# A change to a kernel

A Trainium2 kernel in raw Bass. Each change is traced through the code before it is run; then its result is given, and at the end why.

## The inputs

From the reference program:

~~~python
kernel_name = 'mk_macaron_d2_jaxref_r8_a1fea6'
~~~

The reference program's inputs, by name, type and shape:

~~~text
L0_attn_x: float32 [2, 1024, 128]
L0_attn_Wq: float32 [128, 128]
L0_attn_bq: float32 [128]
L0_attn_Wk: float32 [128, 128]
L0_attn_bk: float32 [128]
L0_attn_Wv: float32 [128, 1024]
L0_attn_bv: float32 [1024]
L0_attn_gamma: float32 [128]
L0_attn_beta: float32 [128]
L0_ffn_W_r: float32 [128, 128]
L0_ffn_W_k: float32 [128, 128]
L0_ffn_W_v: float32 [128, 128]
L0_ffn_mu_r: float32 [128]
L0_ffn_mu_k: float32 [128]
L1_attn_Wq: float32 [128, 128]
L1_attn_Wk: float32 [128, 128]
L1_attn_Wv: float32 [128, 128]
L1_attn_Wbeta: float32 [8, 128]
L1_attn_bbeta: float32 [8]
L1_attn_Walpha: float32 [8, 128]
L1_attn_balpha: float32 [8]
L1_attn_Wo: float32 [128, 128]
L1_attn_bo: float32 [128]
L1_ffn_Wr: float32 [128, 16]
L1_ffn_br: float32 [16]
L1_ffn_W1: float32 [16, 128, 128]
L1_ffn_b1: float32 [16, 128]
L1_ffn_g1: float32 [16, 128]
L1_ffn_be1: float32 [16, 128]
L1_ffn_W2: float32 [16, 128, 128]
L1_ffn_b2: float32 [16, 128]
~~~

## The kernel

This version passes the check below. Parts that the changes do not touch are left out, as marked.

~~~python
from contextlib import ExitStack
import concourse.bass as bass
from concourse import mybir
F32 = mybir.dt.float32
BF16 = mybir.dt.bfloat16
I32 = mybir.dt.int32
ACT = mybir.ActivationFunctionType
ALU = mybir.AluOpType
AX = mybir.AxisListType
P = 128
B, S = 2, 1024
NT = B * S // P
TB = NT // B
NH, DK = 8, 16
# ... lines 15 to 41 left out
def build(nc, A):
    with ExitStack() as ctx:
# ... lines 44 to 71 left out
        stat = sb("stat", [P, NT, 6])
# ... lines 73 to 75 left out
        ps = ctx.enter_context(nc.psum_tensor("ps", [P, 8, 512], F32))
# ... lines 77 to 126 left out
        s_b1 = sem("b1_parts_ready")
        s_b1row = sem("b1_rows_loaded")
        s_clean = sem("rows_cleared")
        s_get, s_ge = sem("g1_be1_turned"), sem("g1_be1_in")
        s_wv = sem("wv_loaded")
        s_wvs = sem("summed_wv_ready")
        class Steps:
            def __init__(self, eng, s):
                self.eng, self.s, self.n = eng, s, 0
            def mark(self, ins):
                ins.then_inc(self.s, 1)
                self.n += 1
                return self.n
            def step(self, ins):
                self.eng.wait_ge(self.s, self.mark(ins))
            def advance(self, chain):
                if chain.last:
                    self.eng.wait_ge(self.s, chain.last)
                chain.last = next(chain.steps, None)
                return chain.last is None
# ... lines 147 to 152 stand in the diff
        def keep_clock(pe, bank, n):
            for _ in range(n):
                pe.matmul(ps[:, bank, :], zerob[:, 0:P], zerob[:, :], start=True, stop=True)
        def bc(ap, shape):
            return ap.to_broadcast(shape)
        class Norm:
            stat = sem("norm_stats")
            xl_v, xl_a = sem("norm_xl_by_vector"), sem("norm_xl_by_scalar")
            tp = sem("norm_turned")
            xt_v, xt_a = sem("norm_xt_by_vector"), sem("norm_xt_by_scalar")
            def __init__(self, first, stride=1):
                self.first, self.stride = first, stride
            def before(self, half):
                return self.first + self.stride * half
        rstd = small[:, 0, 0:NT]
        nmr = small[:, 1, 0:NT]
        mean = small[:, 2, 0:NT]
        def rsqrt(vs, out, v, n, at=12, ti=0):
            y, t, hv = small[:, at, 0:n], small[:, at + 1, 0:n], small[:, at + 2, 0:n]
            yield vs.mark(nc.vector.tensor_scalar(smalli[:, ti, 0:n], v.bitcast(I32), 1, None, ALU.logical_shift_right))
# ... lines 173 to 179 left out
        def norm_vector_stats(dve, vs, n, half, double):
            lo, hi = TB * half, TB * (half + 1)
            for t in range(lo, hi):
                ins = nc.vector.bn_stats(stat[:, t, :], x[:, t, :])
                if t % 2 and t < hi - 1:
                    yield 0
            yield vs.mark(ins)
            me, mo = stat[:, lo:hi, 1], stat[:, lo:hi, 4]
            ve, vo = stat[:, lo:hi, 2], stat[:, lo:hi, 5]
            d, d2, v, v4 = (small[:, i, 0:TB] for i in (4, 5, 6, 7))
            nc.vector.tensor_tensor(d, me, mo, ALU.subtract)
            nc.vector.tensor_tensor(v, ve, vo, ALU.add)
            yield vs.mark(nc.vector.tensor_tensor(mean[:, lo:hi], me, mo, ALU.add))
            nc.vector.tensor_scalar(mean[:, lo:hi], mean[:, lo:hi], 0.5, None, ALU.mult)
            yield vs.mark(nc.vector.tensor_tensor(d2, d, d, ALU.mult))
            yield vs.mark(nc.vector.scalar_tensor_tensor(out=v4, in0=v, scalar=4.0 / P, in1=d2, op0=ALU.mult, op1=ALU.add))
            yield vs.mark(nc.vector.tensor_scalar(v, v4, 0.25, EPS, ALU.mult, ALU.add))
            r = rstd[:, lo:hi]
            yield from rsqrt(vs, r, v, TB)
            if double:
                u, r2 = small[:, 8, 0:TB], small[:, 9, 0:TB]
                yield vs.mark(nc.vector.tensor_tensor(d2, r, r, ALU.mult))
                yield vs.mark(nc.vector.scalar_tensor_tensor(out=u, in0=v4, scalar=0.25, in1=d2, op0=ALU.mult, op1=ALU.mult))
                yield vs.mark(nc.vector.tensor_scalar(u, u, EPS, None, ALU.add))
                yield from rsqrt(vs, r2, u, TB)
                yield vs.mark(nc.vector.tensor_tensor(r, r, r2, ALU.mult))
            nc.vector.scalar_tensor_tensor(out=nmr[:, lo:hi], in0=mean[:, lo:hi], scalar=-1.0, in1=r,
                                           op0=ALU.mult, op1=ALU.mult).then_inc(n.stat, 1)
            for t in range(lo, hi, 2):
                ins = nc.vector.tensor_scalar(xl[:, t, :], x[:, t, :], mean[:, t:t + 1], rstd[:, t:t + 1],
                                              ALU.subtract, ALU.mult)
                if t < hi - 2:
                    yield 0
            ins.then_inc(n.xl_v, 1)
        def norm_scalar_apply(act, n, half):
            act.wait_ge(n.stat, n.before(half) + 1)
# ... lines 216 to 219 left out
        def norm_tensor(pe, n, half):
            pe.wait_ge(n.xl_v, n.before(half) + 1)
            pe.wait_ge(n.xl_a, n.before(half) + 1)
            for g in range(2):
                if n.before(half):
                    pe.wait_ge(n.xt_a if g == 0 else n.xt_v, n.before(half))
                for j in range(4):
                    ins = pe.transpose(ps[:, 6 + g, j * P:(j + 1) * P], xl[:, TB * half + 4 * g + j, :], cc("ident"))
                ins.then_inc(n.tp, 1)
        def xt_out(half, g, permuted):
            if permuted:
                v = xt[:, half, PAD:PAD + S].rearrange("c (j r) -> c j r", j=8)[:, :, 64 * g:64 * g + 64]
                return v
            return xt[:, half, PAD + 512 * g:PAD + 512 * (g + 1)]
        def norm_xt_in(g, permuted):
            if permuted:
                return ps[:, 6 + g, :].rearrange("c (r j) -> c j r", j=8)
            return ps[:, 6 + g, :]
        def norm_scalar_xt(act, n, half, permuted=False, affine=False):
            act.wait_ge(n.tp, 2 * n.before(half) + 1)
            if affine:
                ins = nc.scalar.activation(xt_out(half, 0, permuted), norm_xt_in(0, permuted), ACT.Identity,
                                           bias=wc("beta"), scale=wc("gamma"))
# ... lines 243 to 248 stand in the diff
                ins = nc.vector.tensor_scalar(xt_out(half, 1, permuted), norm_xt_in(1, permuted), wc("gamma"),
                                              wc("beta"), ALU.mult, ALU.add)
            else:
                ins = nc.vector.tensor_copy(xt_out(half, 1, permuted), norm_xt_in(1, permuted))
            ins.then_inc(n.xt_v, 1)
        class Ffn:
            def __init__(self, f, places, k_banks, r_banks, v_banks):
                self.signals(f)
                self.banks = {"k": k_banks, "r": r_banks, "v": v_banks}
                self.xd, self.xr, self.xk = ([arena_f(places[b][i], S) for b in range(B)] for i in range(3))
                self.relu_, self.ka_, self.gate_, self.t_ = (
                    [arena_f(places[q // 2][i] + 512 * (q % 2), 512) for q in range(2 * B)] for i in range(3, 7))
            def bank(self, name, q):
                return ps[:, self.banks[name][q % 2], :]
            def signals(self, f):
                self.mixed = sem(f"f{f}_mixed")
                self.k, self.r, self.v = sem(f"f{f}_k"), sem(f"f{f}_r"), sem(f"f{f}_v")
                self.relu, self.ka = sem(f"f{f}_relu"), sem(f"f{f}_relu_squared")
                self.rs = sem(f"f{f}_gate")
                self.done = sem(f"f{f}_gated")
        def ffn_vector_mix(dve, vs, n, f, half):
            dve.wait_ge(n.xt_a, n.before(half) + 1)
            dve.wait_ge(n.xt_v, n.before(half) + 1)
# ... lines 272 to 371 left out
        turn_at = {o: i for i, (kind, o, k) in enumerate(ring) if kind == "turn"}
        last_mp = {o: i for i, (kind, o, k) in enumerate(ring) if kind == "mp" and k == 31}
# ... lines 374 to 381 left out
        def att_tensor_project(pe, n, half):
            pe.wait_ge(n.xt_a, n.before(half) + 1)
            pe.wait_ge(n.xt_v, n.before(half) + 1)
            if half == 0:
                pe.wait_ge(s_wvs, 2)
            for i, name in enumerate(("att_q", "att_k")):
# ... lines 388 to 399 left out
        def att_scalar_project(act, half, between=None):
            for i in range(2):
                u = 2 * half + i
                if i and between:
                    between()
# ... lines 405 to 410 left out
                nc.scalar.activation(a_parts[:, half, 3 * i, :], a_f[:, :], ACT.Copy).then_inc(a.p1, 1)
                act.wait_ge(a.r1, u + 1)
                nc.scalar.activation(a_parts[:, half, 3 * i + 1, :], a_r[:, :], ACT.Copy).then_inc(a.p2, 1)
        def att_vector_project(dve, half, between=None):
            for i in range(2):
                u = 2 * half + i
                if i and between:
                    between()
# ... lines 419 to 433 left out
        def att_sync_stack(sp, b, store, quads):
            def to_dram(i):
                for k, made in enumerate((a.p1, a.p2, a.p3)):
# ... lines 437 to 461 left out
        def att_tensor(pe, between):
            class done:
                ring = 0
            def ring_units(upto):
                while done.ring < upto:
# ... lines 467 to 514 left out
            for step in range(NSC // 4):
# ... lines 516 to 523 left out
                between(pe, step)
            values(NSC // 4 - 1)
            turn_out(NO - 1)
        def att_vector(dve, vs, between, in_last_octet):
# ... lines 528 to 534 left out
            def ring_units(upto):
                while done.ring < upto:
# ... lines 537 to 555 left out
                    between(dve, u)
# ... lines 557 to 585 left out
        def att_scalar(act, between):
            for i in range(2 * B):
                act.wait_ge(a.stored[i], 48)
            for n in range(NSC):
                o, step = n // 32, n // 4
                between(act, n)
                if n % 64 == 38:
# ... lines 593 to 595 left out
                    nc.scalar.activation(a_ot[:, 0:512], ps[:, 4, :], ACT.Copy).then_inc(a.ot_a, 1)
# ... lines 597 to 600 left out
            between(act, NSC)
# ... lines 602 to 613 left out
        def att_pool_set(pool):
# ... lines 615 to 620 left out
            pool.wait_ge(n1.stat, n1.before(1) + 1)
            nc.gpsimd.memset(a_ks[96:99, 1, :, :], 1.0).then_inc(a.onesk, 1)
        NTL = 2 * S // P + NE - 1
        NGR = (NTL + 3) // 4
        LEAD = 3
# ... lines 626 to 638 left out
        r_ohb = route_f(1324, 64).bitcast(BF16)
        r_e = [route_f(1388 + 32 * b, 4, TB) for b in range(B)]
        r_slot = [route_f(1452 + 16 * b, 2 * TB).bitcast(I32) for b in range(B)]
        r_tab = [route_f(1484 + 32 * b, 32).bitcast(I32) for b in range(B)]
        r_sel = [route_f(1548 + 64 * b, 2, 32) for b in range(B)]
        r_slotf = route_f(1676, 2 * TB)
        r_end = arena_f(19520, 32, NE)
        r_bias = arena_b(20032, 2, 3, P)
        r_tix = [route_f(1692 + b, 1).bitcast(I32) for b in range(B)]
        r_te = route_f(1694, NE)
        r_tc = route_f(1710, 1)
        t_xg = arena_f(0, B, NGR, 4, P)
        t_y = arena_f(8192, 4, 4, P)
        t_yg = arena_f(10240, B, 2, TB, P)
        t_xt = arena_f(14336, 2, 512)
        t_z = arena_f(15360, 4, 4, P)
        t_a = arena_f(17408, 2, 512)
        t_sq = arena_f(18432, 2, 4, P)
        t_ss = arena_f(19456, 2, 8)
        t_rs = arena_f(19472, 2, 8)
# ... lines 659 to 665 stand in the diff
            base, slot, tab = sem("e_bases"), sem("e_slots"), sem("e_tile_table")
            turned, pick = sem("e_bases_turned"), sem("e_tile_one_hot")
            tix = sem("e_tile_experts")
            got, rows_got = [sem(f"e_bias_rows{b}") for b in range(B)], [sem(f"e_bias_rows_in{b}") for b in range(B)]
            gs, gsel = sem("e_scales_summed"), sem("e_scales_in")
            rows_sent = [sem(f"e_rows_sent{b}") for b in range(B)]
            added = sem("e_x_added")
            def __init__(self, i, b, n):
                self.i, self.b, self.n = i, b, n
                self.sent, self.bias, self.brow = self.rows_sent[b], self.got[b], self.rows_got[b]
                self.turn = i // B + 1
                self.all_sent = 16 * 2 * TB * (i // B + 1)
        class t:
            xg = [sem(f"t_rows_loaded{g}") for g in range(NGR)]
            xt, xtc = sem("t_rows_turned"), sem("t_rows_in")
            h, sq, sqr = sem("t_hidden"), sem("t_squared"), sem("t_squares_summed")
            z, zt, ac = sem("t_normed"), sem("t_normed_turned"), sem("t_gelu")
            y, yc = sem("t_out"), sem("t_out_copied")
            ys = [sem(f"t_out_stored{k}") for k in range(4)]
            yg = [sem(f"t_out_gathered{k}") for k in range(4)]
        def tiles_in(g):
            return min(4, NTL - 4 * (g % NGR))
        def moe_tensor_logits(pe, m):
            n, b = m.n, m.b
            pe.wait_ge(n.xt_a, n.before(b) + 1)
            pe.wait_ge(n.xt_v, n.before(b) + 1)
            for k in range(TB):
                ins = pe.matmul(ps[:, LOGIT_BANKS[b], k * NE:(k + 1) * NE], xt[:, b, PAD + k * P:PAD + (k + 1) * P],
                                wc("router"), start=True, stop=True)
            ins.then_inc(m.logits, 1)
        def moe_tensor_count(pe, m):
            bank = COUNT_BANKS[m.b]
# ... lines 698 to 701 left out
        def moe_tensor_turn_bases(pe, m):
            bank = COUNT_BANKS[m.b]
            pe.wait_ge(m.base, m.i + 1)
            pe.transpose(ps[0:NE, bank, 2 * P:3 * P], r_base[:, 0:NE], cc("ident"))
            pe.transpose(ps[0:NE, bank, 3 * P:4 * P], r_base[:, 1:1 + NE], cc("ident")).then_inc(m.turned, 1)
        def moe_tensor_scales(pe, m):
            bank = LOGIT_BANKS[m.b]
            pe.wait_ge(m.pick, m.i + 1)
            pe.wait_ge(s_ge, 1)
            for k in range(2):
                ins = pe.matmul(ps[:, bank, 256 + 32 * k:288 + 32 * k], ge[:, k, :], r_hot[0:NE, 0, :],
                                start=True, stop=True)
            ins.then_inc(m.gs, 1)
        def moe_vector_gap(dve, vs, m):
            b = m.b
            lg, hit, l2 = r_lg, r_t, r_l2
            m1, m2, d, r = (r_e[b][:, i, :] for i in range(4))
            full = [P, TB, NE]
            dve.wait_ge(m.logits, m.i + 1)
            yield vs.mark(nc.vector.tensor_tensor(lg, ps[:, LOGIT_BANKS[b], 0:TB * NE].rearrange("p (t e) -> p t e", e=NE),
                                                  bc(rc("br").unsqueeze(1), full), ALU.add))
            rank = bc(cc("rank").unsqueeze(1), full)
            src = lg
            for mx, oh in ((m1, r_oh[b][:, 0]), (m2, r_oh[b][:, 1])):
                yield vs.mark(nc.vector.tensor_reduce(mx, src, AX.X, ALU.max))
                yield vs.mark(nc.vector.tensor_tensor(hit, src, bc(mx.unsqueeze(2), full), ALU.is_equal))
                yield vs.mark(nc.vector.tensor_tensor(hit, hit, rank, ALU.mult))
                yield vs.mark(nc.vector.tensor_reduce(r, hit, AX.X, ALU.max))
                yield vs.mark(nc.vector.tensor_tensor(oh, hit, bc(r.unsqueeze(2), full), ALU.is_equal))
                if src is lg:
                    yield vs.mark(nc.vector.scalar_tensor_tensor(out=l2, in0=oh, scalar=-3.0e38, in1=lg, op0=ALU.mult,
                                                                 op1=ALU.add))
                src = l2
            nc.vector.tensor_tensor(d, m1, m2, ALU.subtract).then_inc(m.gap, 1)
            nc.vector.tensor_tensor(r_ohb.rearrange("p (e t) -> p t e", e=NE), r_oh[b][:, 0], r_oh[b][:, 1],
                                    ALU.add).then_inc(m.hot, 1)
        def moe_vector_slots(dve, vs, m):
            b = m.b
            bank = COUNT_BANKS[b]
            ends, before = r_run[:, 15:8 + P:8], r_run[:, 7:P:8]
# ... lines 742 to 744 left out
            yield vs.mark(nc.vector.scalar_tensor_tensor(out=r_n, in0=ends, scalar=P - 1.0, in1=before, op0=ALU.add,
# ... lines 746 to 748 left out
            yield vs.mark(nc.vector.scalar_tensor_tensor(out=r_off, in0=r_base[:, 0:NE], scalar=-1.0, in1=before,
# ... lines 750 to 782 left out
        def moe_scalar_scales(act, m):
            act.wait_ge(m.gs, m.i + 1)
            nc.scalar.activation(r_sel[m.b].rearrange("p a b -> p (a b)"), ps[:, LOGIT_BANKS[m.b], 256:320], ACT.Copy)\
                .then_inc(m.gsel, 1)
        def moe_pool_send(pool, m):
            n, b = m.n, m.b
            pool.wait_ge(n.xl_a, n.before(b) + 1)
            pool.wait_ge(n.xl_v, n.before(b) + 1)
# ... lines 791 to 821 left out
            b, u = m.b, NGR * m.i + g
            if g == 0:
                sp.wait_ge(m.sent, m.all_sent)
            if u >= NGR:
                sp.wait_ge(t.xt, u - NGR + 1)
            k = tiles_in(g)
            sp.dma_start(t_xg[:, b, g, 0:k, :],
                         rows_in[b].rearrange("(j p) c -> p j c", p=P)[:, 4 * g:4 * g + k, :]).then_inc(t.xg[g], 16)
        def moe_sync_bias(sp, m):
            sp.wait_ge(m.bias, 16 * m.turn)
            for i in range(3):
                sp.dma_start(brow[8 * i:8 * i + 8, m.b, :, :, :], r_bias[0:32, :, i, :]).then_inc(m.brow, 16)
        def moe_scalar_store(act, m, g):
            b, u = m.b, NGR * m.i + g
            act.wait_ge(t.yc, u + 1)
            k = tiles_in(g)
            act.dma_start(rows_out[b].rearrange("(j p) c -> p j c", p=P)[:, 4 * g:4 * g + k, :],
                          t_y[:, u % 4, 0:k, :]).then_inc(t.ys[u % 4], 16)
        def moe_sync(sp, pair):
            for m in pair:
# ... lines 842 to 848 stand in the diff
            def turn_in(u):
                m, g = pair[(u - u0) // NGR], (u - u0) % NGR
                pe.wait_ge(t.xg[g], 16 * (m.i + 1))
                if u >= u0 + 2:
                    pe.wait_ge(t.xtc, u - 1)
                for j in range(tiles_in(g)):
                    ins = pe.transpose(ps[:, TURN_IN_BANKS[u % 2], j * P:(j + 1) * P], t_xg[:, m.b, g, j, :], cc("ident"))
                ins.then_inc(t.xt, 1)
            def hidden(u):
                m, g = pair[(u - u0) // NGR], (u - u0) % NGR
                k = tiles_in(g)
                if g == 0:
                    pe.wait_ge(m.tab, m.i + 1)
                    pe.wait_ge(m.brow, 48 * m.turn)
                regs = [pe.alloc_register(f"e{u}_{j}") for j in range(4)]
                pe.load(regs, r_tab[m.b][0:1, 4 * g:4 * g + 4])
                at = [pe.snap(r, min_val=0, max_val=(NE - 1) * P) for r in regs]
                where[u] = regs, at
                pe.wait_ge(t.xtc, u + 1)
                if u >= u0 + 4:
                    pe.wait_ge(t.z, u - 3)
                bank = HIDDEN_BANKS[u % 4]
                pe.matmul(ps[:, bank, :], pick[:, g, :], brow[:, m.b, :, 0, :], start=True, stop=False)
                for j in range(k):
                    ins = pe.matmul(ps[:, bank, j * P:(j + 1) * P], t_xt[:, u % 2, j * P:(j + 1) * P],
                                    w1[:, :, :].rearrange("c e f -> c (e f)")[:, bass.ds(at[j], P)], start=False, stop=(j == k - 1))
                ins.then_inc(t.h, 1)
            def turn(u):
                g = (u - u0) % NGR
                pe.wait_ge(t.z, u + 1)
                for j in range(tiles_in(g)):
                    ins = pe.transpose(ps[:, TURN_BANK, j * P:(j + 1) * P], t_z[:, u % 4, j, :], cc("ident"))
                ins.then_inc(t.zt, 1)
            def out(u):
                m, g = pair[(u - u0) // NGR], (u - u0) % NGR
                k = tiles_in(g)
                pe.wait_ge(t.ac, u + 1)
                if u >= u0 + 1:
                    pe.wait_ge(t.yc, u)
                regs, at = where.pop(u)
                pe.matmul(ps[:, OUT_BANK, :], pick[:, g, :], brow[:, m.b, :, 1, :], start=True, stop=False)
                for j in range(k):
                    ins = pe.matmul(ps[:, OUT_BANK, j * P:(j + 1) * P], t_a[:, u % 2, j * P:(j + 1) * P],
                                    w2[:, :, :].rearrange("c e f -> c (e f)")[:, bass.ds(at[j], P)], start=False, stop=(j == k - 1))
# ... lines 893 to 906 stand in the diff
                    turn_in(u + LEAD + 1)
# ... lines 908 to 914 stand in the diff
                k = tiles_in(u)
                act.wait_ge(t.xt, u + 1)
                if u >= u0 + 2:
                    act.wait_ge(t.h, u - 1)
                nc.scalar.activation(t_xt[:, u % 2, 0:P * k], ps[:, TURN_IN_BANKS[u % 2], 0:P * k], ACT.Copy).then_inc(t.xtc, 1)
            def squares(u):
                k = tiles_in(u)
                act.wait_ge(t.h, u + 1)
                if u >= u0 + 2:
                    act.wait_ge(t.sqr, u - 1)
                nc.scalar.activation(t_sq[:, u % 2, 0:k, :], ps[:, HIDDEN_BANKS[u % 4], 0:P * k].rearrange("p (j f) -> p j f", f=P),
                                     ACT.Square).then_inc(t.sq, 1)
            def gelu(u):
                m, g = pair[(u - u0) // NGR], (u - u0) % NGR
                act.wait_ge(t.zt, u + 1)
                if u >= u0 + 2:
                    act.wait_ge(t.y, u - 1)
                for j in range(tiles_in(g)):
                    k = 4 * g + j
                    ins = nc.scalar.activation(t_a[:, u % 2, j * P:(j + 1) * P], ps[:, TURN_BANK, j * P:(j + 1) * P], ACT.Gelu,
                                               bias=r_sel[m.b][:, 1, k:k + 1], scale=r_sel[m.b][:, 0, k:k + 1])
                ins.then_inc(t.ac, 1)
            def out_in(u):
                k = tiles_in(u)
                act.wait_ge(t.y, u + 1)
                if u >= 4:
                    act.wait_ge(t.ys[u % 4], 16 * (u // 4))
                nc.scalar.activation(t_y[:, u % 4, 0:k, :], ps[:, OUT_BANK, 0:P * k].rearrange("p (j f) -> p j f", f=P), ACT.Copy)\
                    .then_inc(t.yc, 1)
            for u in range(u0, u0 + LEAD + 1):
# ... lines 945 to 950 stand in the diff
                gelu(u)
                if u > u0:
                    store(u - 1)
                if u + LEAD + 1 < last:
                    rows(u + LEAD + 1)
                if u + LEAD < last:
                    squares(u + LEAD)
                out_in(u)
            store(last - 1)
        def moe_vector_tiles(dve, vs, pair, behind):
            u0 = NGR * pair[0].i
            def summed(u):
                k = tiles_in(u)
                dve.wait_ge(t.sq, u + 1)
                nc.vector.tensor_reduce(t_ss[:, u // 2 % 2, 4 * (u % 2):4 * (u % 2) + k], t_sq[:, u % 2, 0:k, :], AX.X, ALU.add)\
                    .then_inc(t.sqr, 1)
            def rstds(u):
                k = 4 + tiles_in(u)
                v = t_ss[:, u // 2 % 2, 0:k]
                yield vs.mark(nc.vector.tensor_scalar(v, v, 1.0 / P, EPS, ALU.mult, ALU.add))
                yield from rsqrt(vs, t_rs[:, u // 2 % 2, 0:k], v, k, at=16, ti=1)
            def scaled(u):
                k = tiles_in(u)
                if u >= u0 + 4:
# ... lines 975 to 978 left out
            for u in range(u0, u0 + 2 * NGR, 2):
# ... lines 980 to 982 left out
                vs.finish(Chain(rstds(u + 1)))
                scaled(u)
                scaled(u + 1)
                behind(u - u0)
# ... lines 987 to 1019 left out
        l_vp = arena_f(28032, NT, NH, 2 * DK)
# ... lines 1021 to 1023 left out
        class l:
# ... lines 1025 to 1032 left out
            vp, o, oc = sem("l_values_spread"), sem("l_out"), sem("l_out_in")
            done, y, bo = sem("l_projected"), sem("l_x_added"), sem("l_bias_added")
        def lin_tensor(pe, n):
# ... lines 1036 to 1042 left out
            for b in range(B):
                if b:
                    keep_clock(pe, 5, 16)
                    norm_tensor(pe, n, 1)
                pe.wait_ge(n.xt_a, n.before(b) + 1)
                pe.wait_ge(n.xt_v, n.before(b) + 1)
# ... lines 1049 to 1088 left out
            keep_clock(pe, 4, 12)
            pe.wait_ge(l.te, 2)
            pe.wait_ge(l.ktc, 2)
            pe.wait_ge(l.vp, 3)
# ... lines 1093 to 1102 left out
            def values(t):
# ... lines 1104 to 1112 left out
                for par in range(2):
                    for i in range(4):
                        ins = pe.matmul(ps[32 * i:32 * i + 32, 4 + g % 2, at:at + P], l_vp[:, t, 2 * i + par, :],
# ... lines 1116 to 1140 left out
        def lin_scalar(act, n, after):
            def product_in(t):
                act.wait_ge(l.g, t + 1)
                nc.scalar.activation(l_g[:, t, :], ps[:, t % 4, 0:3 * P], ACT.Copy).then_inc(l.g_in, 1)
# ... lines 1145 to 1147 left out
            norm_scalar_xt(act, n, 1)
# ... lines 1149 to 1164 left out
            act.wait_ge(l.vp, 1)
            for par in range(2):
                nc.scalar.activation(
                    l_vp.rearrange("p t (i two) d -> p t i two d", two=2)[:, :, :, par, DK * par:DK * par + DK],
                    l_g[:, :, 2 * P:3 * P].rearrange("p t (i two d) -> p t i two d", two=2, d=DK)[:, :, :, par, :],
                    ACT.Copy).then_inc(l.vp, 1)
            def q_in(g):
                act.wait_ge(l.qt, g + 1)
                for m in range(4):
                    nc.scalar.activation(l_qm[:, m, 512 * g:512 * (g + 1)], ps[:, 2 + g % 2, :], ACT.Copy,
                                         scale=cc("quarter")[:, m:m + 1]).then_inc(l.qm, 1)
                nc.scalar.activation(l_qt[:, 512 * g:512 * (g + 1)], ps[:, 2 + g % 2, :], ACT.Copy).then_inc(l.qm, 1)
            def k_in(g):
                act.wait_ge(l.kt, g + 1)
                act.wait_ge(l.kv, g + 1)
                nc.scalar.activation(l_kt[:, 512 * g:512 * (g + 1)], ps[:, 6 + g % 2, :], ACT.Copy).then_inc(l.ktc, 1)
# ... lines 1181 to 1191 left out
            for g in range(4):
# ... lines 1193 to 1195 left out
                nc.scalar.activation(l_ot[:, 4 * g:4 * g + 4, :].rearrange("p a b -> p (a b)"), ps[:, 4 + g % 2, :],
                                     ACT.Copy).then_inc(l.oc, 1)
        def lin_rope(eng, src, t4, b, after, each=False):
# ... lines 1199 to 1211 left out
        def lin_vector(dve, vs, n, after):
# ... lines 1213 to 1215 left out
            vs.finish(Chain(norm_vector_stats(dve, vs, n, 1, False)))
            product_in(1)
            product_in(3)
            norm_vector_xt(dve, n, 1)
# ... lines 1220 to 1267 left out
            for t in range(NT):
                if t == 4:
                    states(1)
                for k in range(2):
# ... lines 1272 to 1277 left out
                    if t >= 11:
                        for _ in range(3):
                            vs.advance(stats)
                if t == 8:
                    lin_vector_add(dve, 0)
                if t == 10:
                    lin_vector_add(dve, 1)
                    dve.wait_ge(l.y, 2)
                    stats = Chain(norm_vector_stats(dve, vs, after, 0, False))
            vs.finish(stats)
# ... lines 1288 to 1295 left out
        def lin_pool(pool, n):
            pool.wait_ge(n.xl_a, n.before(1) + 1)
            pool.wait_ge(n.xl_v, n.before(1) + 1)
# ... lines 1299 to 1318 left out
        n2, f2 = Norm(4, 2), Ffn(2, [places((0, 4), (8192, 3)), places((20480, 7))], (6, 7), (6, 7), (6, 7))
        n3 = Norm(5, 2)
        n4 = Norm(8)
        n5 = Norm(10)
        m3 = [Moe(b, b, n3) for b in range(B)]
        m5 = [Moe(2 + b, b, n5) for b in range(B)]
        block = ctx.enter_context(nc.Block())
        @block.sync
        def _(sp):
# ... lines 1328 to 1352 left out
            for i, parts in enumerate((b1p, b2p)):
                sp.dma_start(bias_parts[:, i], parts[:, :, :]).then_inc(s_b1row, 16)
            moe_sync(sp, m3)
            moe_sync(sp, m5)
            out_view = A["out"].rearrange("(t p) d -> p t d", p=P)
            for q in range(8):
                sp.wait_ge(Moe.added, 4 * B + q + 1)
                sp.dma_start(out_view[:, 2 * q:2 * q + 2, :], x[:, 2 * q:2 * q + 2, :]).then_inc(s_out, 16)
            sp.wait_ge(s_out, 128)
        @block.gpsimd
        def _(pool):
            nc.gpsimd.memset(xt[:, :, 0:PAD], 0.0).then_inc(s_set, 1)
            nc.gpsimd.memset(zerob[:, :], 0.0).then_inc(s_set, 1)
            pool.wait_ge(s_w, 48)
            nc.gpsimd.tensor_copy(pick[:, :, :], bc(cc("pick")[0:24].unsqueeze(2), [24, 8, P])).then_inc(s_set, 1)
            nc.gpsimd.tensor_copy(identb[:, :], cc("ident")).then_inc(s_set, 1)
            nc.gpsimd.tensor_copy(onesb[:, :], cc("ones")).then_inc(s_set, 1)
            nc.gpsimd.tensor_scalar(laterb[:, :], cc("causal"), -1.0, None, ALU.add).then_inc(s_set, 1)
            nc.gpsimd.memset(r_run[:, 0:8], 0.0).then_inc(s_set, 1)
            nc.gpsimd.memset(r_base[:, 0:1], 0.0).then_inc(s_set, 1)
# ... lines 1373 to 1382 stand in the diff
            moe_pool_send(pool, m5[0])
            moe_pool_send(pool, m5[1])
            moe_pool_fetch(pool, m5[0])
            moe_pool_fetch(pool, m5[1])
        def tensor_in_attention(pe, step):
            if step == 53:
                pe.wait_ge(a.mpu, len(ring))
                norm_tensor(pe, n2, 0)
            if step == 56:
                ffn_tensor_k(pe, f2, 0)
            if step == 58:
                ffn_tensor_r(pe, f2, 0)
            if step == 60:
                ffn_tensor_v(pe, f2, 0)
        def scalar_in_attention(act, p):
            if p == 198:
                norm_scalar_apply(act, n2, 0)
            if p == 214:
                norm_scalar_xt(act, n2, 0)
            if p == 230:
# ... lines 1403 to 1405 left out
            if p == NSC:
                norm_scalar_apply(act, n3, 0)
        def vector_between(vs):
            stats = Chain(norm_vector_stats(nc.vector, vs, n2, 0, False))
            first = ring_upto(32 * 4 + 12)
            def between(dve, u):
                if first <= u:
                    vs.advance(stats)
                if u == len(ring) - 1:
                    vs.finish(stats)
            return between
        def vector_in_last_octet(dve, vs, add):
            norm_vector_xt(dve, n2, 0)
            ffn_vector_mix(dve, vs, n2, f2, 0)
# ... lines 1420 to 1422 left out
            vs.finish(Chain(norm_vector_stats(dve, vs, n3, 0, False)))
# ... lines 1424 to 1441 left out
        def _(dve):
            vs = Steps(dve, s_v)
            for half in range(2):
                dve.wait_ge(s_x[half], 32)
                vs.finish(Chain(norm_vector_stats(dve, vs, n0, half, False)))
            dve.wait_ge(s_set, 4)
            dve.wait_ge(s_w, 48)
            for half in range(2):
                norm_vector_xt(dve, n0, half)
                ffn_vector_mix(dve, vs, n0, f0, half)
            dve.wait_ge(s_wv, 16)
            nc.vector.tensor_reduce(wvs[:, :], arena_f(28672, P, 8), AX.X, ALU.add).then_inc(s_wvs, 1)
            nc.vector.tensor_reduce(bvs[:, :], rc("bv").rearrange("p (a b) -> p a b", b=8), AX.X, ALU.add)\
                .then_inc(s_wvs, 1)
            ffn_vector_add(dve, vs, f0, 0)
            vs.finish(Chain(norm_vector_stats(dve, vs, n1, 0, True)))
            ffn_vector_add(dve, vs, f0, 1)
            dve.wait_ge(s_get, 1)
            nc.vector.tensor_copy(ge[:, :, :], ps[0:NE, 1, 0:2 * P].rearrange("p (a b) -> p a b", a=2)).then_inc(s_ge, 1)
            norm_vector_xt(dve, n1, 0, permuted=True, affine=True)
            vs.finish(Chain(norm_vector_stats(dve, vs, n1, 1, True)))
            dve.wait_ge(s_wvs, 2)
            att_vector_project(dve, 0, lambda: norm_vector_xt(dve, n1, 1, permuted=True, affine=True))
# ... lines 1465 to 1479 stand in the diff
                if k == 2 * NGR - 2:
                    moe_vector_add(dve, vs, m3[0])
                    vs.finish(Chain(norm_vector_stats(dve, vs, n4, 0, False)))
            moe_vector_tiles(dve, vs, m3, behind_m3)
            norm_vector_xt(dve, n4, 0)
# ... lines 1485 to 1495 stand in the diff
                if k == 2 * NGR - 2:
                    moe_vector_add(dve, vs, m5[0])
            moe_vector_tiles(dve, vs, m5, behind_m5)
            moe_vector_add(dve, vs, m5[1])
        @block.scalar
        def _(act):
            for half in range(2):
                norm_scalar_apply(act, n0, half)
            act.wait_ge(s_w, 48)
            for half in range(2):
                norm_scalar_xt(act, n0, half)
            ffn_scalar_k(act, f0, 0)
            ffn_scalar_r(act, f0, 0)
            ffn_scalar_k(act, f0, 1)
            ffn_scalar_r(act, f0, 1)
            norm_scalar_apply(act, n1, 0)
            norm_scalar_xt(act, n1, 0, permuted=True, affine=True)
            norm_scalar_apply(act, n1, 1)
# ... lines 1514 to 1542 stand in the diff
            keep_clock(pe, 0, CLOCK_FILL)
            pe.wait_ge(s_w, 48)
            pe.wait_ge(s_set, 4)
            for half in range(2):
                norm_tensor(pe, n0, half)
            for half in range(2):
                ffn_tensor_k(pe, f0, half)
                ffn_tensor_r(pe, f0, half)
                ffn_tensor_v(pe, f0, half)
            keep_clock(pe, 0, CLOCK_FILL)
            pe.wait_ge(f0.relu, 4)
            for i, name in enumerate(("g1", "be1")):
                ins = pe.transpose(ps[0:NE, 1, i * P:(i + 1) * P], wc(name), cc("ident"))
            ins.then_inc(s_get, 1)
            norm_tensor(pe, n1, 0)
            pe.wait_ge(s_ge, 1)
            att_tensor_project(pe, n1, 0)
            norm_tensor(pe, n1, 1)
            pe.wait_ge(a.f32, 1)
            keep_clock(pe, 0, CLOCK_FILL)
            att_tensor_project(pe, n1, 1)
            pe.wait_ge(a.onesk, 4)
            att_tensor(pe, tensor_in_attention)
# ... lines 1566 to 1584 stand in the diff
            keep_clock(pe, 0, 6)
# ... lines 1586 to 1600 stand in the diff
        a, n = CCOLS[name]
        c[:, a:a + n] = v
    i = np.arange(P)
    put("ident", np.eye(P))
    put("causal", (i[:, None] <= i[None, :]))
    put("blocks", (i[:, None] // DK == i[None, :] // DK))
    half = DK // 2
    inv = (np.float32(1.0) / np.power(np.float32(10000.0), np.arange(half, dtype=np.float32) / np.float32(half)))
    ang = np.arange(S, dtype=np.float32)[:, None] * inv.astype(np.float32)[None, :]
    for name, f in (("cos", np.cos), ("sin", np.sin)):
        put(name, f(ang).astype(np.float32).reshape(TB, P, half).transpose(1, 0, 2).reshape(P, TB * half))
    put("rank", NE - np.arange(NE)[None, :])
    put("quarter", (i[:, None] // DK) % 4 == np.arange(4)[None, :])
    put("ones", 1.0)
    put("head", i[:, None] // DK == np.arange(NH)[None, :])
    put("tiles", P * np.arange(32)[None, :])
    put("tile", P * i[:, None])
    put("pick", i[:, None] % 8 == np.arange(8)[None, :])
    return c
def kernel(**inputs):
# ... lines 1621 to 1643 left out
~~~

## The check

Each version is built for the chip and then run in the instruction-level simulator with its race detector on. The run must end, and the outputs must be finite and agree with the reference within bounds. A version can fail by a data race, a semaphore race, a deadlock, NaN or inf, wrong values, a read of memory that it has not written, or a refusal by the build. The simulator fills memory that was never written with NaN and refuses most reads of bytes that still belong to an earlier tile. The race detector takes semaphore waits and drains, with what follows from them, as order. Queue order serves between TensorE's matmuls and transposes, except in the row-tile case below; on another engine it does not order a compute instruction's write after an earlier compute instruction's read, whatever the distance. It also counts as data races, when nothing orders them, two engines on one PSUM bank and 32-partition quadrant, reads included; two matmuls from different row tiles of one tiling mode into one bank and quadrant; and two Pool instructions in which different Q7 cores both read or both write the same 16 partitions, the cores being counted from each operand's start partition. A wait on an engine's compute instruction covers its earlier compute instructions. Most reads of SBUF or PSUM bytes last written under another tensor's name are refused, padding included.

## Change 1, to the kernel above

~~~diff
--- before.py
+++ after.py
@@ -147,6 +147,11 @@
             def finish(self, chain):
                 while not self.advance(chain):
                     pass
+            def finish_both(self, one, other):
+                ended = [False, False]
+                while not all(ended):
+                    for i, chain in enumerate((one, other)):
+                        ended[i] = ended[i] or self.advance(chain)
         class Chain:
             def __init__(self, steps):
                 self.steps, self.last = steps, 0
@@ -243,6 +248,10 @@
             else:
                 ins = nc.scalar.activation(xt_out(half, 0, permuted), norm_xt_in(0, permuted), ACT.Copy)
             ins.then_inc(n.xt_a, 1)
+        def norm_scalar_xt_both(act, n, half):
+            norm_scalar_xt(act, n, half)
+            act.wait_ge(n.tp, 2 * n.before(half) + 2)
+            nc.scalar.activation(xt_out(half, 1, False), norm_xt_in(1, False), ACT.Copy).then_inc(n.xt_v, 1)
         def norm_vector_xt(dve, n, half, permuted=False, affine=False):
             dve.wait_ge(n.tp, 2 * n.before(half) + 2)
             if affine:
@@ -659,7 +668,8 @@
         TURN_IN_BANKS = (0, 1)
         HIDDEN_BANKS = (2, 3, 4, 5)
         TURN_BANK, OUT_BANK = 6, 7
-        LOGIT_BANKS, COUNT_BANKS = (0, 4), (1, 5)
+        LOGIT_BANKS, COUNT_BANKS = (0, 6), (1, 7)
+        FILL_BANK = 2
         class Moe:
             logits, gap, gate = sem("e_logits"), sem("e_logit_gap"), sem("e_gate")
             hot, count = sem("e_one_hot"), sem("e_counts")
@@ -842,7 +852,7 @@
                 moe_sync_bias(sp, m)
                 for g in range(NGR):
                     moe_sync_load(sp, m, g)
-        def moe_tensor(pe, pair):
+        def moe_tensor(pe, pair, between):
             u0 = NGR * pair[0].i
             last = u0 + 2 * NGR
             where = {}
@@ -893,14 +903,15 @@
                 ins.then_inc(t.y, 1)
                 for r in regs:
                     pe.free_register(r)
+            turn_in(u0)
+            for u in range(u0, u0 + LEAD):
+                turn_in(u + 1)
+                hidden(u)
+                between(u - u0)
             for m in pair:
                 pe.wait_ge(m.slot, m.i + 1)
                 pe.wait_ge(m.pick, m.i + 1)
                 pe.wait_ge(m.gsel, m.i + 1)
-            for u in range(u0, u0 + LEAD + 1):
-                turn_in(u)
-                if u < u0 + LEAD:
-                    hidden(u)
             for u in range(u0, last):
                 turn(u)
                 if u + LEAD + 1 < last:
@@ -908,7 +919,7 @@
                 if u + LEAD < last:
                     hidden(u + LEAD)
                 out(u)
-        def moe_scalar(act, pair):
+        def moe_scalar(act, pair, between):
             u0 = NGR * pair[0].i
             last = u0 + 2 * NGR
             def rows(u):
@@ -945,6 +956,7 @@
                 rows(u)
                 if u < u0 + LEAD:
                     squares(u)
+            between()
             def store(u):
                 moe_scalar_store(act, pair[(u - u0) // NGR], (u - u0) % NGR)
             for u in range(u0, last):
@@ -1373,10 +1385,9 @@
             pool.wait_ge(s_set, 8)
             att_pool_set(pool)
             att_pool_negmax(pool, Steps(pool, s_p))
-            pool.wait_ge(n2.stat, n2.before(1) + 1)
-            nc.gpsimd.memset(l_vp[:, :, :, :], 0.0).then_inc(l.vp, 1)
             moe_pool_send(pool, m3[0])
             moe_pool_send(pool, m3[1])
+            nc.gpsimd.memset(l_vp[:, :, :, :], 0.0).then_inc(l.vp, 1)
             moe_pool_fetch(pool, m3[0])
             moe_pool_fetch(pool, m3[1])
             lin_pool(pool, n4)
@@ -1465,15 +1476,14 @@
             att_vector_project(dve, 1)
             att_vector(dve, vs, vector_between(vs), vector_in_last_octet)
             dve.wait_ge(s_set, 8)
-            norm_vector_xt(dve, n3, 0)
-            vs.finish(Chain(norm_vector_stats(dve, vs, n2, 1, False)))
-            vs.finish(Chain(moe_vector_gap(dve, vs, m3[0])))
-            norm_vector_xt(dve, n2, 1)
+            norms = Chain(norm_vector_stats(dve, vs, n2, 1, False))
+            for _ in range(16):
+                vs.advance(norms)
+            vs.finish_both(norms, Chain(moe_vector_gap(dve, vs, m3[0])))
             ffn_vector_mix(dve, vs, n2, f2, 1)
             vs.finish(Chain(moe_vector_slots(dve, vs, m3[0])))
             ffn_vector_add(dve, vs, f2, 1)
             vs.finish(Chain(norm_vector_stats(dve, vs, n3, 1, False)))
-            norm_vector_xt(dve, n3, 1)
             vs.finish(Chain(moe_vector_gap(dve, vs, m3[1])))
             vs.finish(Chain(moe_vector_slots(dve, vs, m3[1])))
             def behind_m3(k):
@@ -1485,11 +1495,11 @@
             moe_vector_add(dve, vs, m3[1])
             lin_vector(dve, vs, n4, n5)
             dve.wait_ge(l.y, 4)
-            norm_vector_xt(dve, n5, 0)
-            vs.finish(Chain(moe_vector_gap(dve, vs, m5[0])))
-            vs.finish(Chain(norm_vector_stats(dve, vs, n5, 1, False)))
+            norms = Chain(norm_vector_stats(dve, vs, n5, 1, False))
+            for _ in range(10):
+                vs.advance(norms)
+            vs.finish_both(norms, Chain(moe_vector_gap(dve, vs, m5[0])))
             vs.finish(Chain(moe_vector_slots(dve, vs, m5[0])))
-            norm_vector_xt(dve, n5, 1)
             vs.finish(Chain(moe_vector_gap(dve, vs, m5[1])))
             vs.finish(Chain(moe_vector_slots(dve, vs, m5[1])))
             def behind_m5(k):
@@ -1514,29 +1524,28 @@
             att_scalar_project(act, 0, lambda: norm_scalar_xt(act, n1, 1, permuted=True, affine=True))
             att_scalar_project(act, 1)
             att_scalar(act, scalar_in_attention)
-            norm_scalar_xt(act, n3, 0)
+            norm_scalar_xt_both(act, n3, 0)
             norm_scalar_apply(act, n2, 1)
+            norm_scalar_xt_both(act, n2, 1)
             moe_scalar_gate(act, m3[0])
-            norm_scalar_xt(act, n2, 1)
             ffn_scalar_k(act, f2, 1)
             ffn_scalar_r(act, f2, 1)
             norm_scalar_apply(act, n3, 1)
-            norm_scalar_xt(act, n3, 1)
+            norm_scalar_xt_both(act, n3, 1)
             moe_scalar_scales(act, m3[0])
             moe_scalar_gate(act, m3[1])
-            moe_scalar_scales(act, m3[1])
-            moe_scalar(act, m3)
+            moe_scalar(act, m3, lambda: moe_scalar_scales(act, m3[1]))
             norm_scalar_apply(act, n4, 0)
             norm_scalar_xt(act, n4, 0)
             lin_scalar(act, n4, n5)
-            norm_scalar_xt(act, n5, 0)
+            norm_scalar_xt_both(act, n5, 0)
             moe_scalar_gate(act, m5[0])
             norm_scalar_apply(act, n5, 1)
-            norm_scalar_xt(act, n5, 1)
+            norm_scalar_xt_both(act, n5, 1)
             moe_scalar_scales(act, m5[0])
             moe_scalar_gate(act, m5[1])
             moe_scalar_scales(act, m5[1])
-            moe_scalar(act, m5)
+            moe_scalar(act, m5, lambda: None)
         @block.tensor
         def _(pe):
             pe.wait_ge(s_set, 2)
@@ -1566,19 +1575,27 @@
             norm_tensor(pe, n3, 0)
             pe.wait_ge(a.done, NO)
             moe_tensor_logits(pe, m3[0])
+            keep_clock(pe, FILL_BANK, 6)
             norm_tensor(pe, n2, 1)
             moe_tensor_count(pe, m3[0])
+            keep_clock(pe, FILL_BANK, 10)
             ffn_tensor_k(pe, f2, 1)
             ffn_tensor_r(pe, f2, 1)
             ffn_tensor_v(pe, f2, 1)
             moe_tensor_turn_bases(pe, m3[0])
+            keep_clock(pe, FILL_BANK, 26)
             norm_tensor(pe, n3, 1)
             moe_tensor_scales(pe, m3[0])
             moe_tensor_logits(pe, m3[1])
+            keep_clock(pe, FILL_BANK, 12)
             moe_tensor_count(pe, m3[1])
-            moe_tensor_turn_bases(pe, m3[1])
-            moe_tensor_scales(pe, m3[1])
-            moe_tensor(pe, m3)
+            keep_clock(pe, FILL_BANK, 16)
+            def between_m3(k):
+                if k == 0:
+                    moe_tensor_turn_bases(pe, m3[1])
+                if k == 2:
+                    moe_tensor_scales(pe, m3[1])
+            moe_tensor(pe, m3, between_m3)
             pe.wait_ge(t.yc, 2 * NGR)
             norm_tensor(pe, n4, 0)
             lin_tensor(pe, n4)
@@ -1586,15 +1603,17 @@
             pe.wait_ge(l.y, 4)
             norm_tensor(pe, n5, 0)
             moe_tensor_logits(pe, m5[0])
+            keep_clock(pe, FILL_BANK, 12)
             moe_tensor_count(pe, m5[0])
             norm_tensor(pe, n5, 1)
             moe_tensor_turn_bases(pe, m5[0])
+            moe_tensor_logits(pe, m5[1])
             moe_tensor_scales(pe, m5[0])
-            moe_tensor_logits(pe, m5[1])
             moe_tensor_count(pe, m5[1])
             moe_tensor_turn_bases(pe, m5[1])
             moe_tensor_scales(pe, m5[1])
-            moe_tensor(pe, m5)
+            keep_clock(pe, FILL_BANK, 36)
+            moe_tensor(pe, m5, lambda k: None)
 def shape_constants(np):
     c = np.zeros((P, CTOTAL), np.float32)
     def put(name, v):
~~~

### Trace

1. The hunks, in order.
- `finish_both` advances two Vector chains in turn, both using `s_v`.
- `norm_scalar_xt_both` has ScalarE also copy bank 7 into the second part of `xt` and increment `n.xt_v`.
- `LOGIT_BANKS` becomes (0, 6), `COUNT_BANKS` (1, 7), and `FILL_BANK` is 2.
- `moe_tensor` gets `between`. `turn_in(u0)` to `turn_in(u0+3)` and three `hidden` calls move above the waits on `m.slot`, `m.pick` and `m.gsel`.
- `moe_scalar` gets `between()` after its first loop.
- Pool: the wait on `n2.stat` goes, and the `l_vp` memset moves after both sends.
- Vector: four `norm_vector_xt` calls go (n3 twice, n2 half 1, n5 twice counted by norm), and stats chains interleave with `moe_vector_gap`.
- Scalar: `_both` forms replace the old ones, and `moe_scalar_scales(m3[1])` moves into `moe_scalar`.
- Tensor: fills into bank 2, m3[1] bases and scales moved inside the tile loop, m5[1] logits moved before m5[0] scales.
Correction to the count: five `norm_vector_xt` calls go: n3 half 0, n2 half 1, n3 half 1, n5 half 0, n5 half 1.

2. `xt_v` now has two incrementing engines. Can a wait be met by the wrong one? n2 half 0 gives 5 (Vector). n3 half 0 has `before` 5, and ScalarE increments to 6 after `tp` >= 12. Those transposes follow `pe.wait_ge(n.xt_v, 5)`. n2 half 1 gives 7 and n3 half 1 gives 8, both from ScalarE. Vector makes 9 for n4 only after `tp` >= 18, which follows the PE's wait for 8. n5 half 0 waits for 10 in the same way and ScalarE makes 11, then 12. Every handover is ordered through `norm_tensor`.

3. Vector no longer waits on `tp` itself. Is `xl` half 1 overwritten for n3 while the PE still reads n2's copy? `ffn_vector_mix` waits for `xt_a` and `xt_v` at 7; ScalarE makes that `xt_v` after `tp` >= 14. This covers both transposed banks and ScalarE's `norm_scalar_apply(n2, 1)` reads of `rstd` and `nmr`. For n5 half 1, the previous norm to use `xl` half 1 is n4 half 1, turned before `norm_vector_xt(dve, n, 1)` in `lin_vector`. Stats n2 half 1 start after `vs.finish` of n3 half 0, and `s_v` waits cover the earlier Vector writes of `x`.

4. `xt` half 0 for n3, second part: does ScalarE overwrite what Vector's n2 mix reads? It waits for `tp` >= 12, the PE waited for n3's `xl_v`, and that increment is in Vector's program after the mix and after covering waits. Half 1 follows the same path with `tp` >= 16.

5. `finish_both`: each `advance` waits for that chain's own last count, and a finished chain is skipped by `ended[i] or`. Any surplus `advance` calls in `range(16)` would get `None` from `next`, which is harmless. Stats use `small` and `stat`; the gap uses `r_*` names. The base of `route_f` is left out, but both sets were already live beside each other.

6. Pool: `l_vp` covers arena floats 28032 to 32128. f2's half 1 at (20480, 7) ends at 27648 if each place is 1024 floats. The sends wait for n3's `xl_a` and `xl_v`, later than the removed `n2.stat` wait. ScalarE reads the memset's result only after `act.wait_ge(l.vp, 1)`.

7. Banks 6 and 7 for m3[1]. Logits wait for `xt_a` and `xt_v` at 8, so both norm copies are done. Scales at bank 6, columns 256 to 319, are read by ScalarE with `gsel`. The first `turn` writes bank 6 below `pe.wait_ge(m.gsel, m.i + 1)`. The first `out` writes bank 7 below the slot and pick waits. Bank 2 fills start after `xt_a` >= 6, with ScalarE's attention over.

8. Does the new loop deadlock? PE: `turn_in(0)`, `turn_in(1)` (u=k+1), `hidden(0)` needing `xtc` 1, bases m3[1], `turn_in(2)` needing `xtc` 1, `hidden(1)` needing 2, `turn_in(3)` needing 2, `hidden(2)` needing 3, scales m3[1]. ScalarE: rows 0, squares 0 (`h` 1), rows 1, squares 1 (`h` 2), rows 2 (`h` 1), squares 2 (`h` 3, `sqr` 1), rows 3 (`h` 2), scales. Vector's `summed(0)` follows m3[1]'s slots, which can get the bases turned at k = 0. These counts have no cycle. One dependency remains: `moe_sync_bias` precedes the loads and the m3[0] fetch follows `moe_pool_send(m3[1])`. Not all waits of that send are printed, so a block stays possible; the slot lines are left out.

9. Banks 0 and 1 for m3[0] now meet the early `turn_in`. Bank 1 holds counts and turned bases, read by Vector. `moe_tensor_scales(m3[0])` already waited for `m.pick`, and `count(m3[1])` uses Vector's later one-hot, so bank 1 has an order.

10. Bank 0: `moe_tensor_scales(m3[0])` writes columns 256 to 319. ScalarE reads them: `act.wait_ge(m.gs, m.i + 1)`, activation from `ps[:, LOGIT_BANKS[m.b], 256:320]`, `.then_inc(m.gsel, 1)`. `turn_in(0)` writes `ps[:, TURN_IN_BANKS[0], j * P:(j + 1) * P]` for j = 0..3, all of bank 0. Does anything make the PE wait for that read? Formerly the `gsel` loop stood ahead of it. Now:
- `turn_in(0)` waits only for `t.xg[0]` >= 16, since `u >= u0 + 2` is false.
- `logits(m3[1])` waits for `xt_a` and `xt_v` at 8. ScalarE makes both in `norm_scalar_xt_both(act, n3, 1)`, before `moe_scalar_scales(act, m3[0])`.
- `t.xg[0]` follows SP, which follows `m.bias` and `m.sent`, hence Pool and Vector's slots. The printed Pool waits name `xl_a` and `xl_v`, made before the scales.
- ScalarE's next increment after the read is `m.gap` for m3[1]; no printed wait takes it before `turn_in(0)`.
- `xtc` from rows(0) would order it, but that first reaches the PE in `hidden(0)`, after `turn_in(0)`.
No printed path orders the read ahead of the write.

11. The same for m5: `turn_in(16)` writes bank 0 with only `t.xg[0]` >= 48, as `m.i` is 2. ScalarE's read for m5[0] is acknowledged by `gsel`, waited for after `turn_in(19)`. The 36 fills before it give time, not order. The Trainium skill's page "PSUM — Partial Sum Buffer" says a TensorE write and a ScalarE read in one bank and quadrant need semaphore guarding, and the columns here even coincide.

12. m5's moved logits: Vector may start gap m5[1] before the PE's m5[0] scales read `r_hot`. The printed gap lines do not write that name. The lines of the slots that rewrite it are left out.

13. Ranking. First is bank 0, ScalarE's read of m3[0]'s scales against `turn_in(0)`: the guard that carried it moved below the access, and no printed wait replaces it. It repeats in m5. The possible blocks of steps 8 and 12 rest on unseen lines. A hidden wait on that `m.gap` increment in the Pool's m3[0] send would rescue step 10, and that limits certainty. The forecast is a data race on PSUM bank 0.

Verdict before the run: it fails with a data race (chance of passing: 33 in 100).

### Result

The version failed with a data race.

~~~text
PsumBankConflict: PSUM bank conflict (core 0): PE WRITE(ps) and the earlier Activation READ(ps) both use PSUM bank 0, partitions 0-31, and nothing orders them: the earlier instruction is Activation instruction #341 and engine PE is only synchronized with Activation instructions through #340.
Prior Instruction I-4325 : ACT Activation wait:S[e_scales_summed]>=1 out=[dt.float32@route_set+1548:[[1712, 128], [1, 64]]] in=[dt.float32@ps_set+256:[[4096, 128], [1, 64]], 0, 1, 0] func=ActivationFunctionType.Copy  update:S[e_scales_in]++1
Current Instruction I-6830 :  PE Matmult wait:S[t_rows_loaded0]>=16 out=[dt.float32@ps_set:[[4096, 128], [1, 128]]] in=[dt.float32@cst_set:[[709, 128], [1, 128]], dt.float32@arena_set:[[32128, 128], [1, 128]]] start_tensor_calc=True stop_tensor_calc=True is_transpose=True tile_size=(128, 128) tile_position=(0, 0) 
~~~

## Trying a fix

Steps 10 and 11 found it: Activation #341 (I-4325) reads bank 0 columns 256 to 319 after `e_scales_summed` >= 1, while PE I-6830, `turn_in(0)`, writes there knowing only #340. `pair[0].gsel` must precede `turn_in(u0)`; placed in `moe_tensor`, that wait also mends m5.

~~~diff
--- before.py
+++ after.py
@@ -904,4 +904,5 @@
                 for r in regs:
                     pe.free_register(r)
+            pe.wait_ge(pair[0].gsel, pair[0].i + 1)
             turn_in(u0)
             for u in range(u0, u0 + LEAD):
~~~

The wait asks for 1 in m3 and 3 in m5. ScalarE supplies each without needing a tile, so it closes no cycle. The m3[1] increment comes after the wait, and m5[1]'s after the counted one on ScalarE. Bank 6 keeps its later `gsel` wait. The run reached `turn_in(0)` past its row load, which speaks against a block in the m3[0] send. What remains is a fault behind the first, likely in left-out slot lines. Chance of passing: 82 in 100.

The patched version passed the check.

The pass confirms that the added `gsel` wait closes the conflict and that the check finds no further fault behind it; the patched version was not run on a chip. One detail before the run needs correcting: I-6830 is the first transpose of `turn_in(0)` and writes columns 0 to 127, not columns 256 to 319. Those lie in the output of the transpose for j = 2, and the reported conflict rests on the shared bank and quadrant. The patch cures the fault. It gives up only the start of `turn_in(u0)` before pair[0]'s scales are read, and makes the later `gsel` wait for pair[0] redundant. The m3 wait was not tested without the m5 one, so the m5 wait's need is not proven by a run.

## Why change 1 failed

The deciding rule is in the message and in the Trainium skill's page "PSUM — Partial Sum Buffer": a TensorE write and a ScalarE read in one bank and quadrant need a semaphore. Before the change, the loop with `pe.wait_ge(m.gsel, m.i + 1)` stood above every `turn_in`. A chip is exposed too. An overlap raises `PSUM_COLLISION` and mostly gives the reader wrong data, and a late read would take turned rows as scales.

The trace in hindsight. Step 10 decided it: "No printed path orders the read ahead of the write." One sentence of step 6 is false: after `act.wait_ge(l.vp, 1)` ScalarE does not read the memset's result. It reads `l_g` and writes parts of `l_vp` over the zeros, and the PE reads `l_vp` as a matmul operand after `pe.wait_ge(l.vp, 3)`. The wait is still needed, as it orders ScalarE's writes after the memset, so the step's conclusion stands.

Step 13 kept a reserve that an unseen wait on `m.gap` might order the pair; the message settles that none does in m3. Step 8's possible block through `moe_pool_send` and step 12's early m5[1] logits rested on left-out lines. The patched version keeps both orders and passes, so neither fails the check. Step 11's repeat in m5 was never reported by a run, since the first one ended at m3; the patched version guards it with `gsel` >= 3. Steps 5 and 9 also leaned on unprinted names or slot lines.

To carry over. When waits are moved down past hoisted PE work, list each PSUM bank that the hoisted writes reuse, and check that a wait still orders every earlier reader on another engine before the first write into its bank and quadrant. That may be the wait on the reader's own increment, or another path of waits that covers the read.
